# Reworking the PE warm-up matmuls (operands, counts and placement) in the last attention group, routing and expert start, and the order of the first expert row fetches

A Trainium2 kernel in raw Bass, reviewed for correctness before it was run.

## The reference

~~~python
import numpy as np
import jax
import jax.numpy as jnp
def _softmax(x, axis=-1):
    return jax.nn.softmax(x, axis=axis)
def _gelu(x):
    return jax.nn.gelu(x, approximate=True)
def _silu(x):
    return jax.nn.silu(x)
def _sigmoid(x):
    return jax.nn.sigmoid(x)
def _layernorm(x, axis=-1, eps=1e-05):
    m = jnp.mean(x, axis=axis, keepdims=True)
    v = jnp.var(x, axis=axis, keepdims=True)
    return (x - m) / jnp.sqrt(v + eps)
def _scatter_add(tgt, idx, src, axis=0):
    return tgt.at[idx].add(src)
def _segment_sum(src, seg, n):
    return jax.ops.segment_sum(src, seg, n)
kernel_name = 'mk_flamingo_gated_d1_seqx_r4_f23f47'
def setup_inputs(seed: int=0):
    np.random.seed(seed)
    _w = jnp.asarray
    def _rec_inputs():
        import jax
        import jax.numpy as jnp
        _rk = jax.random.key(seed)
        x = -0.0002928 + 1 * jax.random.normal(jax.random.fold_in(_rk, 1), (32, 112, 256), jnp.float32)
        _lenS = 112 - jax.random.randint(jax.random.fold_in(_rk, 7), (32,), 0, max(1, 112 // 4) + 1, jnp.int32)
        _lenS2 = 375 - jax.random.randint(jax.random.fold_in(_rk, 8), (32,), 0, max(1, 375 // 4) + 1, jnp.int32)
        _ctx_1024P = jax.random.normal(jax.random.fold_in(_rk, 11), (32, 16, 256), jnp.float32)
        _ctx_1024c = jax.random.dirichlet(jax.random.fold_in(_rk, 511), 0.3 * jnp.ones((16,), jnp.float32), (32, 375))
        _ctx_1024t = jnp.einsum('bsk,bkd->bsd', _ctx_1024c, _ctx_1024P)
        _ctx_1024t = _ctx_1024t * jax.lax.rsqrt(jnp.mean(jnp.square(_ctx_1024t)) + 1e-12) * 0.953939
        ctx_1024 = -1.39393e-06 + 0.999914 * (_ctx_1024t + 0.3 * jax.random.normal(jax.random.fold_in(_rk, 611), (32, 375, 256), jnp.float32))
        _g = jax.random.normal(jax.random.fold_in(_rk, 9001), (2, 1), jnp.float32)
        _g = jnp.sign(_g) * jnp.maximum(jnp.abs(_g), 1.0) + (_g == 0) * 1.0
        g_xattn = _g[0]
        g_ffn = _g[1]
        return (x, ctx_1024, g_xattn, g_ffn)
    x, ctx_1024, g_xattn, g_ffn = _rec_inputs()
    def _L0_xattn_setup():
        import jax, jax.numpy as jnp
        import numpy as np
        EMBED_DIM = 256
        NUM_HEADS = 16
        HEAD_DIM = EMBED_DIM // NUM_HEADS
        WINDOW = 128
        B, S_Q, S_K = (2, 512, 512)
        def apply_rope(x):
            Dh = x.shape[-1]
            half = Dh // 2
            pos = jnp.arange(x.shape[2], dtype=jnp.float32)
            inv_freq = 1.0 / 10000.0 ** (jnp.arange(0, half, dtype=jnp.float32) / half)
            ang = pos[:, None] * inv_freq[None, :]
            cos = jnp.cos(ang)[None, None, :, :].astype(x.dtype)
            sin = jnp.sin(ang)[None, None, :, :].astype(x.dtype)
            x1, x2 = (x[..., :half], x[..., half:])
            return jnp.concatenate([x1 * cos - x2 * sin, x1 * sin + x2 * cos], axis=-1)
        key = jax.random.key(seed)
        ks = jax.random.split(key, 11)
        scale = 1.0 / np.sqrt(EMBED_DIM)
        inp = {'query': jax.random.normal(ks[0], (B, S_Q, EMBED_DIM), jnp.float32), 'key': jax.random.normal(ks[1], (B, S_K, EMBED_DIM), jnp.float32), 'value': jax.random.normal(ks[2], (B, S_K, EMBED_DIM), jnp.float32), 'Wq': jax.random.normal(ks[3], (EMBED_DIM, EMBED_DIM), jnp.float32) * scale, 'bq': jnp.zeros((EMBED_DIM,), jnp.float32), 'Wk': jax.random.normal(ks[4], (EMBED_DIM, EMBED_DIM), jnp.float32) * scale, 'bk': jnp.zeros((EMBED_DIM,), jnp.float32), 'Wv': jax.random.normal(ks[5], (EMBED_DIM, EMBED_DIM), jnp.float32) * scale, 'bv': jnp.zeros((EMBED_DIM,), jnp.float32), 'Wo': jax.random.normal(ks[6], (EMBED_DIM, EMBED_DIM), jnp.float32) * scale, 'bo': jnp.zeros((EMBED_DIM,), jnp.float32)}
        return inp
    _L0_xattn_all = _L0_xattn_setup()
    _L0_xattn_in = {k: v for k, v in _L0_xattn_all.items() if k in ('Wq', 'bq', 'Wk', 'bk', 'Wv', 'bv', 'Wo', 'bo')}
    del _L0_xattn_all
    def _L0_ffn_setup():
        import jax, jax.numpy as jnp
        import numpy as np
        E, G, TOPK = (32, 16, 2)
        HID, INTER, A_INTER = (256, 512, 128)
        CAP_FACTOR = 1.25
        SCALE = 0.05
        def _stats(x):
            mean = x.mean(-1, keepdims=True)
            std = jnp.std(x, axis=-1, keepdims=True, ddof=1)
            mn = x.min(-1, keepdims=True)
            mx = x.max(-1, keepdims=True)
            l2 = jnp.linalg.norm(x, axis=-1, keepdims=True)
            sp = (jnp.abs(x) < 1e-06).astype(x.dtype).mean(-1, keepdims=True)
            return jnp.concatenate([mean, std, mn, mx, l2, sp], -1)
        key = jax.random.key(seed)
        ks = jax.random.split(key, 8)
        B, N = (4, 256)
        s = lambda k, shape, sc: jax.random.normal(k, shape, jnp.float32) * sc
        return {'x': jax.random.normal(ks[0], (B, N, HID), jnp.float32), 'r1_w': s(ks[1], (HID // 2, HID + 6), 0.02), 'r1_b': jnp.zeros((HID // 2,), jnp.float32), 'r2_w': s(ks[2], (E, HID // 2), 0.02), 'w_up': s(ks[3], (E, 2 * INTER, HID), 0.02), 'w_down': s(ks[4], (E, HID, INTER), 0.02), 'a_up': s(ks[5], (G, 2 * A_INTER, HID), 0.02), 'a_down': s(ks[6], (G, HID, A_INTER), 0.02)}
    _L0_ffn_all = _L0_ffn_setup()
    _L0_ffn_in = {k: v for k, v in _L0_ffn_all.items() if k in ('r1_w', 'r1_b', 'r2_w', 'w_up', 'w_down', 'a_up', 'a_down')}
    del _L0_ffn_all
    return {'x': x, 'ctx_1024': ctx_1024, 'g_xattn': g_xattn, 'g_ffn': g_ffn, 'L0_xattn_Wq': _L0_xattn_in['Wq'], 'L0_xattn_bq': _L0_xattn_in['bq'], 'L0_xattn_Wk': _L0_xattn_in['Wk'], 'L0_xattn_bk': _L0_xattn_in['bk'], 'L0_xattn_Wv': _L0_xattn_in['Wv'], 'L0_xattn_bv': _L0_xattn_in['bv'], 'L0_xattn_Wo': _L0_xattn_in['Wo'], 'L0_xattn_bo': _L0_xattn_in['bo'], 'L0_ffn_r1_w': _L0_ffn_in['r1_w'], 'L0_ffn_r1_b': _L0_ffn_in['r1_b'], 'L0_ffn_r2_w': _L0_ffn_in['r2_w'], 'L0_ffn_w_up': _L0_ffn_in['w_up'], 'L0_ffn_w_down': _L0_ffn_in['w_down'], 'L0_ffn_a_up': _L0_ffn_in['a_up'], 'L0_ffn_a_down': _L0_ffn_in['a_down']}
def reference(x, ctx_1024, g_xattn, g_ffn, L0_xattn_Wq, L0_xattn_bq, L0_xattn_Wk, L0_xattn_bk, L0_xattn_Wv, L0_xattn_bv, L0_xattn_Wo, L0_xattn_bo, L0_ffn_r1_w, L0_ffn_r1_b, L0_ffn_r2_w, L0_ffn_w_up, L0_ffn_w_down, L0_ffn_a_up, L0_ffn_a_down):
    import jax
    import jax.numpy as jnp
    def _L0_xattn_ref(query, key, value, Wq, bq, Wk, bk, Wv, bv, Wo, bo):
        import jax, jax.numpy as jnp
        import numpy as np
        EMBED_DIM = 256
        NUM_HEADS = 16
        HEAD_DIM = EMBED_DIM // NUM_HEADS
        WINDOW = 128
        B, S_Q, S_K = (2, 512, 512)
        def apply_rope(x):
            Dh = x.shape[-1]
            half = Dh // 2
            pos = jnp.arange(x.shape[2], dtype=jnp.float32)
            inv_freq = 1.0 / 10000.0 ** (jnp.arange(0, half, dtype=jnp.float32) / half)
            ang = pos[:, None] * inv_freq[None, :]
            cos = jnp.cos(ang)[None, None, :, :].astype(x.dtype)
            sin = jnp.sin(ang)[None, None, :, :].astype(x.dtype)
            x1, x2 = (x[..., :half], x[..., half:])
            return jnp.concatenate([x1 * cos - x2 * sin, x1 * sin + x2 * cos], axis=-1)
        Bq, Sq, D = query.shape
        Sk = key.shape[1]
        H, Dh = (NUM_HEADS, HEAD_DIM)
        def proj(x, W, b):
            return (x @ W.T + b).reshape(x.shape[0], x.shape[1], H, Dh).transpose(0, 2, 1, 3)
        q = apply_rope(proj(query, Wq, bq))
        k = apply_rope(proj(key, Wk, bk))
        v = proj(value, Wv, bv)
        q = q * Dh ** (-0.5)
        scores = jnp.einsum('bhqd,bhkd->bhqk', q, k)
        q_idx = jnp.arange(Sq)[:, None]
        kv_idx = jnp.arange(Sk)[None, :]
        rel = kv_idx - q_idx
        mask = (rel > 0) | (rel < -WINDOW)
        mask4 = mask[None, None, :, :]
        neg = jnp.finfo(scores.dtype).min
        scores = jnp.where(mask4, neg, scores)
        probs = jax.nn.softmax(scores, axis=-1)
        all_masked = jnp.all(mask4, axis=-1, keepdims=True)
        probs = jnp.where(all_masked, jnp.zeros((), probs.dtype), probs)
        out = jnp.einsum('bhqk,bhkd->bhqd', probs, v)
        out = out.transpose(0, 2, 1, 3).reshape(Bq, Sq, D)
        return out @ Wo.T + bo
    def _L0_ffn_ref(x, r1_w, r1_b, r2_w, w_up, w_down, a_up, a_down):
        import jax, jax.numpy as jnp
        import numpy as np
        E, G, TOPK = (32, 16, 2)
        HID, INTER, A_INTER = (256, 512, 128)
        CAP_FACTOR = 1.25
        SCALE = 0.05
        def _stats(x):
            mean = x.mean(-1, keepdims=True)
            std = jnp.std(x, axis=-1, keepdims=True, ddof=1)
            mn = x.min(-1, keepdims=True)
            mx = x.max(-1, keepdims=True)
            l2 = jnp.linalg.norm(x, axis=-1, keepdims=True)
            sp = (jnp.abs(x) < 1e-06).astype(x.dtype).mean(-1, keepdims=True)
            return jnp.concatenate([mean, std, mn, mx, l2, sp], -1)
        B, N, C = x.shape
        xf = x.reshape(-1, C)
        T = xf.shape[0]
        cap = int(CAP_FACTOR * T / E)
        ri = jnp.concatenate([xf, _stats(xf)], -1)
        h = jax.nn.gelu(ri @ r1_w.T + r1_b, approximate=False)
        probs = jax.nn.softmax(h @ r2_w.T, -1)
        topp, topi = jax.lax.top_k(probs, TOPK)
        wnorm = topp / topp.sum(-1, keepdims=True)
        eids = jnp.arange(E)
        hit = topi[..., None] == eids
        routed = hit.any(1)
        Wc = jnp.where(hit, wnorm[..., None], 0.0).sum(1)
        score = jnp.where(routed, probs, -jnp.inf)
        idx = jnp.argsort(-score, axis=0)[:cap].T
        valid = jnp.take_along_axis(routed.T, idx, 1)
        w = jnp.take_along_axis(Wc.T, idx, 1) * valid
        xe = xf[idx]
        up = jnp.einsum('eci,eji->ecj', xe, w_up)
        gate, upv = jnp.split(up, 2, axis=-1)
        hact = jax.nn.silu(gate) * upv
        ye = jnp.einsum('ecj,eoj->eco', hact, w_down)
        out = jnp.zeros((T, C), xf.dtype).at[idx.reshape(-1)].add((w[..., None] * ye).reshape(-1, C))
        Wmask = jnp.zeros((T, E), xf.dtype).at[idx, eids[:, None]].add(w)
        gw = SCALE * Wmask.reshape(T, G, E // G).sum(-1)
        aup = jnp.einsum('tc,gjc->tgj', xf, a_up)
        ag, av = jnp.split(aup, 2, axis=-1)
        ah = jax.nn.silu(ag) * av
        ay = jnp.einsum('tgj,goj->tgo', ah, a_down)
        out = out + jnp.einsum('tg,tgo->to', gw, ay)
        return out.reshape(B, N, C)
    x = x + jnp.tanh(g_xattn[0]) * _L0_xattn_ref(_layernorm(x, axis=-1), ctx_1024, ctx_1024, L0_xattn_Wq, L0_xattn_bq, L0_xattn_Wk, L0_xattn_bk, L0_xattn_Wv, L0_xattn_bv, L0_xattn_Wo, L0_xattn_bo)
    x = x + jnp.tanh(g_ffn[0]) * _L0_ffn_ref(_layernorm(x, axis=-1), L0_ffn_r1_w, L0_ffn_r1_b, L0_ffn_r2_w, L0_ffn_w_up, L0_ffn_w_down, L0_ffn_a_up, L0_ffn_a_down)
    return x
_drawn_inputs = setup_inputs
def setup_inputs(seed=0):
    import zlib
    import numpy as np
    out = dict(_drawn_inputs(seed))
    spreads = {'L0_xattn_bq': (0.0, 0.451),
     'L0_xattn_bk': (0.0, 0.8),
     'L0_xattn_bv': (0.0, 0.1),
     'L0_xattn_bo': (0.0, 0.1),
     'L0_ffn_r1_b': (0.0, 0.8)}
    factors = {'L0_ffn_r1_w': 6.894,
     'L0_ffn_r2_w': 6.897,
     'L0_ffn_w_up': 6.885,
     'L0_ffn_w_down': 6.885,
     'L0_ffn_a_up': 8.0,
     'L0_ffn_a_down': 8.0}
    for name, (base, spread) in spreads.items():
        noise = np.random.default_rng([zlib.crc32(name.encode()), seed]).standard_normal(out[name].shape)
        drawn = base * np.exp(spread * noise) if base else spread * noise
        out[name] = jnp.asarray(drawn.astype(out[name].dtype))
    for name, factor in factors.items():
        out[name] = (out[name] * factor).astype(out[name].dtype)
    return out
~~~

## The kernel before

This version passed the check below.

Parts that the change does not touch are left out, as marked.

~~~python
from contextlib import ExitStack
import numpy as np
import concourse.bass as bass
from concourse import mybir
F32 = mybir.dt.float32
BF16 = mybir.dt.bfloat16
I32 = mybir.dt.int32
ALU = mybir.AluOpType
ACT = mybir.ActivationFunctionType
X = mybir.AxisListType.X
NB, T, C = 32, 112, 256
NH, DH = 16, 16
WINDOW = 128
assert T <= WINDOW
GB = 4
NG = NB // GB
NT = GB * T
HU = 4
NU = NH // HU
GU = GB * NU
NE, NGRP, INTER, AINTER = 32, 16, 512, 128
HID = 128
NST = 6
QR = 32
assert GB * QR == 128
TOKENS = NB * T
CAP = int(1.25 * TOKENS / NE)
HC = CAP // 2
ROW = C + NE
FIND = 8
FINDS = -(-CAP // FIND)
PAD = FIND * FINDS
HALF = PAD // 2
WAKE = 8
assert HALF % FIND == 0 and HC <= HALF
NCH, CHB = 4, NB // 4
GROUP_OF = (4, 4, 8, 16)
LISTS = len(GROUP_OF)
FIRST_OF = [sum(GROUP_OF[:g]) for g in range(LISTS + 1)]
assert FIRST_OF[LISTS] == NE
LCH = [128 // n for n in GROUP_OF]
LT = [NB // n * T for n in LCH]
LIST_BANKS = (3, 6, 7, 2)
LAST_ROUNDS = {11: (0,), 12: (1,), 13: (2, 3)}
RANKS, FOUND_AHEAD = 4, 5
LIST_PARTS = RANKS + FINDS + 1
LIST_STEPS = {
    1: [(e, k) for e in (0, 1) for k in (2, 2, 3, 3, 4, 4, 4)],
    2: [(1, 4), (2, 4), (2, 4), (3, 2), (3, 3)] + [(3, 4)] * 4 + [(e, k) for e in (4, 5) for k in (2, 3, 3, 4, 4, 4, 4)],
    3: [(6, 4), (7, 4), (8, 4), (8, 4)] + [(e, k) for e in range(9, 13) for k in (2, 3, 4, 4, 4)]}
BASES_IN, PLACED_IN = {2: 2, 7: 3}, {2: 1, 6: 2, 14: 3}
LISTED = 16
STARTED = {1: RANKS + FOUND_AHEAD, 2: 0, 3: 0}
LIST_AT = [(at, g, STARTED[g] + n) for g, steps in LIST_STEPS.items() for n, at in enumerate(steps)]
assert all(STARTED[g] + len(steps) >= LIST_PARTS for g, steps in LIST_STEPS.items())
DIGITS, DBITS, ROUNDS, CANDS = 3, 10, 5, 3
TAKEN = 320
KEPT = CHB * T - TAKEN
WHOLE = "counts of up to 896 are whole in 16 bits"
WARM = 12
IDLE = {7: 24, 12: 7, 14: 2}
ABOVE, NOWHERE = float(2 << DBITS), float(3 << DBITS - 1)
KE = INTER // 128
KD = KE + 1
WE_COLS = 2 * 2 * INTER + KE * C
WA_COLS = 2 * 2 * AINTER + C
SCALE = 0.05
TAB = {}
_at = 0
for _name, _n in (("ident", 128), ("cos", T), ("sin", T), ("causal", T), ("parity", 2),
                  ("rev", NE), ("chunk", 128), ("seek", PAD), ("spare", 2), ("share", 1)):
    TAB[_name] = slice(_at, _at + _n)
    _at += _n
TAB_COLS = _at
TAB_FIRST = TAB["parity"].stop
def table():
    t = np.zeros((128, TAB_COLS), np.float32)
    t[:, TAB["ident"]] = np.eye(128)
    half = DH // 2
    freq = (1.0 / 10000.0 ** (np.arange(half, dtype=np.float32) / half)).astype(np.float32)
# ... lines 81 to 93 left out
STEPS_OF = [4 ** (ROUNDS - 1 - r) for r in range(ROUNDS)]
BOUND_COLS = (CANDS + 1) * ROUNDS + CANDS + 1
SRT_COLS = BOUND_COLS + 4 * ROUNDS
# ... lines 97 to 102 left out
LAYOUTS = sorted(set(GROUP_OF))
LAY, LAY_COLS = {}, 0
# ... lines 105 to 107 left out
PARTS_OF = [n // NCH for n in LCH]
REGROUP = sum(PARTS_OF)
WAY = {"regroup": [sum(PARTS_OF[:g]) for g in range(LISTS)], "spread": REGROUP,
       "chunk": {n: REGROUP + LISTS + 2 * i for i, n in enumerate(LAYOUTS)},
       "before": {n: REGROUP + LISTS + 2 * i + 1 for i, n in enumerate(LAYOUTS)}}
WAYS = REGROUP + LISTS + 2 * len(LAYOUTS)
# ... lines 114 to 155 left out
FRONT = [(0, "K", 0), (2, "K", 1), (3, "V", 0), (4, "X", 0), (5, "X", 1), (6, "Q", 0), (8, "Q", 1), (11, "V", 1)]
FRONT_FIRST = [(0, "K", 0), (1, "K", 1), (2, "V", 0), (4, "X", 0), (5, "X", 1), (6, "Q", 0), (7, "Q", 1), (9, "V", 1)]
ROTATE_FIRST = (0, 1, 6, 7)
WARM_FIRST = {("X", 1): 3, ("V", 1): 14}
LN1_FIRST, BIAS_FIRST = 0, 8
OUT = [(NU * b + 9, "O", b) for b in range(GB)]
ROUTE = [(GU + 10, "T", 0), (GU + 11, "T", 1), (GU + 14, "S", 0), (GU + 15, "H", 0)]
HIDDEN = ROUTE[-1][0] - GU
KINDS = (FRONT, OUT, ROUTE)
FIRST = (0, 0, 1)
STEPS = GU
TURN, WEIGH, DENOM, SUMS, ATT = 2, 5, 6, 7, 8
ROTATE = (1, 5, 7, 9)
EMPTIED = (0, 2)
# ... lines 170 to 172 left out
XF_STATS = {10: ("mean", "min"), 12: ("max", "zeros")}
SIZES = 9
LOGITS = {1: (0, 1), 3: (2, 3), 7: (4, 5), 20: (6,)}
EARLY_ROWS = (slice(0, 16), slice(16, 24), slice(24, 28))
SHIFTED, RAISED = (3, 7, 22), (4, 8, 22)
PARTS = 8
APART = 3e38
CHOOSE = {5: ((0, 0), (0, 1)), 7: ((0, 2),), 9: ((0, 3), (0, 4)), 15: ((0, 5), (1, 0), (1, 1)),
          16: ((0, 6), (0, 7)), 18: ((1, 2),), 19: ((1, 3),), 20: ((1, 4),), 22: ((1, 5),),
          29: ((1, 6), (1, 7)), 30: tuple((2, part) for part in range(PARTS))}
HIDDEN_ROWS, HIDDEN_BANK = 11, 1
TABLES = 13
SETUP = 2
# ... lines 186 to 202 left out
BS, BO, BM = (0, 1, 2, 3), 4, (5, 6, 7)
BANKS_FIRST = {("K", 0): BM[0], ("K", 1): BM[1], ("V", 0): BM[2], ("X", 0): BS[2], ("X", 1): BS[3],
# ... lines 205 to 207 left out
POOL_LINKS, DVE_LINKS = 22, 20
# ... lines 209 to 215 left out
def program(nc, d, ctx):
    def sb(name, shape, dt=F32):
        return ctx.enter_context(nc.sbuf_tensor(name, shape, dt))
    def sem(name):
        return ctx.enter_context(nc.semaphore(name))
# ... lines 221 to 236 left out
    pairs = [ctx.enter_context(nc.psum_tensor(f"pair{i}", [128, 2, 512], F32)) for i in range(2)]
    banks = [pairs[i // 2][:, i % 2, :] for i in range(4)]
    banks += [ctx.enter_context(nc.psum_tensor(f"bank{i}", [128, 512], F32)) for i in range(4, 8)]
    ARENA = 25440
    arena = sb("arena", [128, ARENA])
    used = [0]
    def take(parts, shape, dt=F32):
        n = int(np.prod(shape))
        words = n if dt in (F32, I32) else (n + 1) // 2
# ... lines 246 to 288 left out
    stt = we[1][0][:, 2 * NT:2 * NT + T]
    pcos = [we[1][1][:, i * NT:(i + 1) * NT] for i in range(2)]
    warm = we[1][0][0:T, 0:NT // 2]
    size = we[1][0][0:T, 3 * NT:3 * NT + GB * C].rearrange("p (b c) -> p b c", b=GB)
    used[0] = 0
    prb, w0, w1 = (take(T, [NB, NE]) for _ in range(3))
# ... lines 295 to 300 left out
    digit_bits = [take(128, [CHB * T], I32) for _ in range(DIGITS)]
    digit = [take(128, [CHB * T], F16) for _ in range(DIGITS)]
    live = [digit[0]] + [take(128, [CHB * T], F16) for _ in range(DIGITS - 1)]
    over = take(128, [CHB * T], F16)
    junk = [take(128, [CHB * T], F16) for _ in range(CANDS)]
    reached, scalar_cand = take(128, [CANDS + 1]), take(128, [2])
    cnt = take(128, [4], F16)
    found = take(128, [DIGITS])
    lay = take(128, [LAY_COLS])
    ways = take(128, [WAYS, 128], F16)
    bound, low = take(128, [2], F16), [take(128, [1]) for _ in range(2)]
    bound_of = take(128, [LISTS, 2])
    kept = [None] + [take(128, [LT[g]], F16) for g in range(1, LISTS)]
    ranks = [take(128, [max(LT)], BF16) for _ in range(4)]
    bases = take(128, [LISTS, 2])
# ... lines 316 to 325 left out
    yr = [take(HC, [2, C]) for _ in range(2)]
    fill = hpre[0:HC, 0:2 * ROW].rearrange("p (s c) -> p s c", s=2)
    zero = hpre[0:HC, 0:2 * C].rearrange("p (s c) -> p s c", s=2)
    s_tab, s_const, s_wv = sem("tables_in"), sem("weights_in"), sem("value_weights_in")
    s_q0 = sem("first_queries_roped")
# ... lines 331 to 356 left out
    GV = {}
# ... lines 358 to 369 left out
            eng.wait_ge(s, v)
    def rows_stored(eng):
        for s in (s_xout, s_xfc):
            eng.wait_ge(s, GV[s])
    def groups(eng_fori, body, chain=None, per_trip=0):
        body(-1, 1, True, False, False)
        body(0, 0, True, True, False)
        with eng_fori(0, (NG - 2) // 2) as i:
            if chain:
                chain.enter(i, per_trip)
            body(2 * i + 1, 1, True, True, True, i + 2)
            body(2 * i + 2, 0, True, True, True, i + 2)
            if chain:
                chain.leave((NG - 2) // 2)
        body(NG - 1, 1, False, True, True)
        body(NG, 0, False, False, True)
    def keep_warm(times, weights, data, bank=BS[0]):
        for _ in range(times):
            nc.tensor.matmul(banks[bank][0:T, 0:NT], weights, data, start=True, stop=True)
    PIECE = 512
    PIECES = WE_COLS // PIECE
    w_sem = [sem(f"expert_in{i}") for i in range(4)]
    a_sem = [sem("adapter_in0"), sem("adapter_in1")]
    s_xr = [sem(f"xr_in{i}") for i in range(4)]
    s_added = sem("rows_added")
    def load_expert(e, j):
        for i in range(PIECES):
            cols = slice(i * PIECE, (i + 1) * PIECE)
            nc.sync.dma_start(we[j // 2][j % 2][:, cols], d["w_experts"][e][:, cols]).then_inc(w_sem[j], 16)
    def load_adapter(p, slot):
        nc.sync.dma_start(wa[slot][:], d["w_adapters"][p]).then_inc(a_sem[slot], 16)
    def load_pair(p, slot):
        load_expert(2 * p, 2 * slot)
        load_adapter(p, slot)
        load_expert(2 * p + 1, 2 * slot + 1)
    s_lg, s_sub, s_e = sem("logits_ready"), sem("logits_shifted"), sem("exp_of_logits")
    s_dig, s_scr, s_set = sem("digits_in"), sem("scores_by_token"), sem("scores_turned")
# ... lines 407 to 415 left out
    EARLY = (NG - 1) * GB
    assert EARLY_ROWS[-1].stop == EARLY
    LATE = slice(EARLY, NB)
# ... lines 419 to 424 left out
    def routing_scalar(act):
# ... lines 426 to 443 left out
        for g in range(1, LISTS):
            nc.scalar.copy(kept[g], list_bank(g)).then_inc(s_second, 1)
    def logits(pe, rows, bank, start=0):
        for b in range(rows.start, rows.stop):
            pe.wait_ge(s_mf[2], FIRST[2] + len(ROUTE) * (b // GB + 1))
            at = start + (b - rows.start) * NE
            last = nc.tensor.matmul(banks[bank][0:T, at:at + NE], hpre[:, b * T:(b + 1) * T], r2t[:],
                                    start=True, stop=True)
        last.then_inc(s_lg, 1)
    def routing_tensor(pe):
        logits(pe, LATE, BS[0])
        for j in range(CHB):
            if j % GB == 0:
                pe.wait_ge(s_scr, j // GB + 1)
            last = nc.tensor.transpose(banks[2 + j // GB][:, (j % GB) * T:(j % GB + 1) * T],
                                       sc_flat[:, j * 128:(j + 1) * 128], ident[0:T, 0:T])
            if j % GB == GB - 1:
                last.then_inc(s_set, 1)
        pe.wait_ge(s_cand, 1)
        for r in range(DIGITS * ROUNDS):
            nc.tensor.matmul(banks[4][:, 0:CANDS + 1], same, needed, start=True, stop=False)
            if r in LAST_ROUNDS:
                pe.wait_ge(s_lay, 16 * 2)
                pe.wait_ge(s_live, 1)
                for g in LAST_ROUNDS[r]:
                    for h in range(PARTS_OF[g]):
                        last = nc.tensor.matmul(list_bank(g), ways[:, WAY["regroup"][g] + h, :],
                                                live[DIGITS - 1][:, h * LT[g]:(h + 1) * LT[g]],
                                                start=(h == 0), stop=(h == PARTS_OF[g] - 1))
                last.then_inc(s_regrouped, 1)
            pe.wait_ge(s_cnt, 2 * r + 2)
            nc.tensor.matmul(banks[4][:, 0:CANDS], same, cnt[:, 0:CANDS], start=False, stop=False)
            nc.tensor.matmul(banks[4][:, 1:2], half, cnt[:, 3:4], start=False, stop=True).then_inc(s_tot, 1)
            pe.wait_ge(s_cand, r // ROUNDS * (ROUNDS + 1) + r % ROUNDS + 2)
        pe.wait_ge(s_bound, 1)
        for g in range(LISTS):
            out = banks[4][:, 8:10] if g == 0 else banks[5][:, 2 * g - 2:2 * g]
            last = nc.tensor.matmul(out, ways[:, WAY["spread"] + g, :], bound, start=True, stop=True)
            if g in (0, LISTS - 1):
                last.then_inc(s_spread, 1)
        list_bases(pe, 0, banks[4][:, 16:18])
        pe.wait_ge(s_second, LISTS - 1)
        for h in range(2):
            if h == 1:
                pe.wait_ge(s_wake, 1)
                keep_warm(3, ident[0:T, 0:T], tab[0:T, 0:NT])
            pe.wait_ge(s_found, h + 1)
            place_rows(0, h, banks[5 + h][0:HC, 0:GROUP_OF[0]])
    def list_bank(g):
        return banks[LIST_BANKS[g]][:, 0:LT[g]]
    def place_rows(g, h, out):
        nc.tensor.matmul(out, row_id[g][:, h * HC:(h + 1) * HC], lay[:, LAY[GROUP_OF[g]][0]],
                         start=True, stop=True).then_inc(s_placed, 1)
    def list_bases(pe, g, out):
        pe.wait_ge(s_counted, g + 1)
        n = GROUP_OF[g]
        nc.tensor.matmul(out, ways[:, WAY["before"][n], :], counts[:, g, 1:3], start=True, stop=False)
        nc.tensor.matmul(out, ways[:, WAY["chunk"][n], :], counts[:, g, 0:2], start=False, stop=True).then_inc(s_base, 1)
    over_b = lambda a, n: a.unsqueeze(1).to_broadcast([T, n, NE])
    over_e = lambda a: a.unsqueeze(2).to_broadcast([T, a.shape[1], NE])
    def shift_logits(dve, link, rows, bank, count, start=0):
        n = rows.stop - rows.start
        dve.wait_ge(s_lg, count)
        lg = banks[bank][0:T, start:start + n * NE].rearrange("p (b e) -> p b e", e=NE)
        link(nc.vector.tensor_reduce(col[0][:, rows], lg, X, ALU.max))
        link(nc.vector.tensor_tensor(w0[:, rows, :], lg, over_e(col[0][:, rows]), ALU.subtract))
        dve.sem_inc(s_sub, 1)
    def choose(dve, link, rows, part, count):
# ... lines 512 to 528 left out
        elif part == 4:
            link(nc.vector.scalar_tensor_tensor(u, v, APART, over_b(tab[0:T, TAB["rev"]], n), ALU.mult, ALU.add))
        elif part == 6:
            link(nc.vector.tensor_tensor(v, u, second(key8), ALU.is_ge))
# ... lines 533 to 550 left out
    def search_setup(link):
        nc.vector.memset(counts[:, :, 0], 0.0)
        for j, n in enumerate((CAP, CAP - NCH * TAKEN // 2, 2 * CAP - TOKENS, -1)):
            nc.vector.memset(needed[:, j:j + 1], -n / NCH)
        nc.vector.tensor_copy(same, tab[:, TAB["chunk"]])
        nc.vector.tensor_scalar(half, tab[:, TAB["chunk"]], 0.5, None, ALU.mult)
        for g in range(LISTS):
            nc.vector.tensor_copy(place[g][:, LT[g]:], tab[:, TAB["seek"]])
        link(nc.vector.tensor_scalar(shift, tab[:, TAB["seek"]], -1.0, None, ALU.add))
    def routing_vector(dve, link):
        shift_logits(dve, link, LATE, BS[0], NG)
# ... lines 562 to 678 left out
    def list_slots(dve, g, h, rows):
        dve.wait_ge(s_placed, h + 1 if g == 0 else 2 * g + 2)
        return nc.vector.tensor_scalar(slot_row[:, h, FIRST_OF[g]:FIRST_OF[g + 1]], rows, tab[0:HC, TAB["spare"]][:, h:h + 1], None,
                                       ALU.add)
    s_xet, s_xrt, s_up, s_th, s_hh, s_yt, s_yts, s_yw, s_yr = (sem(n) for n in (
# ... lines 684 to 686 left out
    LAST = NE - 4
# ... lines 688 to 694 left out
    def experts_pool(pool):
        attention_done(pool)
        pool.wait_ge(s_wout, 16)
        pool.wait_ge(s_fo, 16 * 2)
        def fetch(e, h):
            nc.gpsimd.indirect_dma_start(xr[e % 4][:, h, :], None, d["rows"], bass.IndirectOffsetOnAxis(
                ap=slot_row[:, h, e:e + 1], axis=0)).then_inc(s_xr[e % 4], 16)
        def add(e):
            wait(pool, s_added, 32 * e)
            plain(pool)
            pool.wait_ge(s_yr, e + 1)
            plain(pool)
            for h in range(2):
                if e == NE - 1 and h == 1:
                    pool.wait_ge(s_yr, NE + 1)
                nc.gpsimd.indirect_dma_start(d["out"], bass.IndirectOffsetOnAxis(
                    ap=slot_row[:, h, e:e + 1], axis=0), yr[e % 2][:, h, :], None,
                    compute_op=ALU.add).then_inc(s_added, 16)
        for h in range(2):
            pool.wait_ge(s_slot, h + 1)
            for e in range(3):
                fetch(e, h)
        for h in range(2):
            fetch(3, h)
        for e in range(NE):
            add(e)
            if e + 3 in FIRST_OF[1:LISTS]:
                pool.wait_ge(s_slot, 2 + FIRST_OF.index(e + 3))
            if e and e + 3 < NE:
                fetch(e + 3, 0)
                fetch(e + 3, 1)
        pool.wait_ge(s_added, 32 * NE)
    def experts_scalar(act):
        def rows_turned(e, j):
            act.wait_ge(s_xrt, e + 1)
            nc.scalar.copy(xet[j % 2].rearrange("p c t -> p (c t)"), banks[4][:, 0:2 * CAP]).then_inc(s_xet, 1)
        def expert(e, j, last):
            for k in range(KD):
                n, m = KD * e + k, KD * j + k
                act.wait_ge(s_up, n + 1)
                wait(act, s_gs, n - 1)
                nc.scalar.activation(th[m % 2], banks[m % 4][:, 0:CAP], ACT.Tanh, scale=0.5).then_inc(s_th, 1)
# ... lines 737 to 749 left out
    def experts_vector(dve, link):
# ... lines 751 to 783 left out
        for e in range(LISTED):
            expert(e, e % 4, e == 0, True)
        with nc.vector.Fori(LISTED // 4, NE // 4) as i:
            for j in range(4):
                expert(4 * i + j, j, False)
        turned(NE - 1, 3, True)
    def experts_tensor(pe):
        def turn_rows(e, j, loads):
            pe.wait_ge(s_xr[j], 32 * loads)
            wait(pe, s_xet, e)
            for c in range(2):
                for h in range(2):
                    last = nc.tensor.transpose(banks[4][:, c * CAP + h * HC:c * CAP + (h + 1) * HC],
                                               xr[j][:, h, c * 128:(c + 1) * 128], ident[0:HC, 0:HC])
            last.then_inc(s_xrt, 1)
        def up(e, j, k):
# ... lines 800 to 802 left out
            for part in range(2):
                for c in range(2):
                    col0 = c * 2 * width + part * width + at
                    last = nc.tensor.matmul(banks[m % 4][:, part * CAP:(part + 1) * CAP], w[:, col0:col0 + 128],
                                            xet[j % 2][:, c, :], start=(c == 0), stop=(c == 1))
            last.then_inc(s_up, 1)
        def down(e, j, k):
# ... lines 810 to 813 left out
            for o in range(2):
                last = nc.tensor.matmul(banks[5][:, o * CAP:(o + 1) * CAP], w[:, col0 + o * 128:col0 + (o + 1) * 128],
                                        hh[j % 2][:, k, :], start=(k == 0 and o == 0), stop=(k == KD - 1 and o == 1))
            if k == KD - 1:
                last.then_inc(s_yt, 1)
        def turn_back(e, j):
# ... lines 820 to 823 left out
            for h in range(2):
                for o in range(2):
                    last = nc.tensor.transpose(banks[7][0:HC, h * C + o * 128:h * C + (o + 1) * 128],
                                               yt[j % 2][:, o, h * HC:(h + 1) * HC], ident)
            last.then_inc(s_yw, 1)
        def later_lists(e):
# ... lines 830 to 840 left out
                pe.wait_ge(w_sem[j], 16 * PIECES * loads)
                if j % 2 == 0:
                    pe.wait_ge(a_sem[j // 2], 16 * loads)
                pe.wait_ge(s_xet, e + 1)
                for k in range(KD):
                    up(e, j, k)
                    if listing and k == 2:
                        later_lists(e)
                    if k == 0 and not (first and j == 0):
                        turn_back(e - 1, (j - 1) % 4)
                    if k >= 2:
                        down(e, j, k - 2)
                if j < 3:
                    turn_rows(e + 1, j + 1, loads)
                elif not last_four:
                    turn_rows(e + 1, 0, loads + 1)
                down(e, j, KD - 2)
                down(e, j, KD - 1)
        pe.wait_ge(s_slot, 2)
        keep_warm(1, ident[0:T, 0:T], tab[0:T, 0:NT])
        list_bases(pe, 1, banks[7][:, 0:2])
        keep_warm(3, ident[0:T, 0:T], tab[0:T, 0:NT])
        turn_rows(0, 0, 1)
        for i in range(LISTED // 4):
            four(i, i + 1, i == 0, False, True)
        with nc.tensor.Fori(LISTED // 4, NE // 4 - 1) as i:
            four(i, i + 1, False, False)
        four(NE // 4 - 1, NE // 4, False, True)
        turn_back(NE - 1, 3)
    @block.sync
    def _(sp):
        nc.sync.dma_start(ctxt[0], d["ctx"][0]).then_inc(s_ctx[0], 16)
        nc.sync.dma_start(xin, x_rows[:, 0:GB, :]).then_inc(s_xin, 16)
        nc.sync.dma_start(wq, d["wq"]).then_inc(s_wq, 16)
        nc.sync.dma_start(wv, d["wv"]).then_inc(s_wv, 16)
        for dst, name in ((wo, "wo"), (r1t, "r1t"), (r1s, "r1s"), (r1b, "r1b"), (r2t[:], "r2t")):
            nc.sync.dma_start(dst, d[name]).then_inc(s_const, 16)
        def fill_slots():
            sp.wait_ge(s_filled, 1)
            nc.sync.dma_start(d["rows"][TOKENS:TOKENS + CAP, :].rearrange("(s p) c -> p s c", p=HC),
# ... lines 881 to 917 left out
    def _(pool):
        link = Chain(pool, s_pool)
        nc.gpsimd.memset(hpre[0:HC, 0:2 * ROW], 0.0).then_inc(s_filled, 1)
        nc.gpsimd.memset(st, 0.0).then_inc(s_stz, 1)
        nc.gpsimd.memset(half_pow[:, 0:4], -0.5)
# ... lines 923 to 936 left out
        def rope(n, par, z):
            wait(pool, s_rot, 4 * n + z + 1)
            link(nc.gpsimd.tensor_tensor(prot[z % 2].rearrange("p (b t) -> p b t", b=GB),
                                         prot[z % 2].rearrange("p (b t) -> p b t", b=GB),
                                         tab[:, TAB["sin"]].unsqueeze(1).to_broadcast([128, GB, T]), ALU.mult))
            if z < 2:
                wait(pool, s_kz, GB * (n - 1))
# ... lines 944 to 948 left out
        def spread(n, par, b):
# ... lines 950 to 952 left out
            signal(pool, nc.gpsimd.tensor_tensor(
                kz[b % 2], kt[par][:, :, b * T:(b + 1) * T].unsqueeze(2).to_broadcast([128, 2, 2, T]),
                tab[:, TAB["parity"]].unsqueeze(1).unsqueeze(3).to_broadcast([128, 2, 2, T]),
                ALU.mult), s_kz, GB * n + b + 1)
        def ln2_rstd(r):
# ... lines 958 to 1001 left out
    def _(act):
        nc.scalar.dma_start(wk, d["wk"]).then_inc(s_wk, 16)
        nc.scalar.dma_start(bqk, d["bqk"]).then_inc(s_bqk, 16)
        nc.scalar.dma_start(gates[:, 0:2], d["gates"].partition_broadcast(128)).then_inc(s_gl, 16)
        nc.scalar.dma_start(tab[:, 0:TAB_FIRST], d["table"][:, 0:TAB_FIRST]).then_inc(s_tab, 16)
        nc.scalar.dma_start(gbo, d["bo"].partition_broadcast(T)).then_inc(s_bo, 16)
        nc.scalar.dma_start(bvb, d["bv"].partition_broadcast(T)).then_inc(s_const, 16)
        nc.scalar.dma_start(tab[:, TAB_FIRST:], d["table"][:, TAB_FIRST:]).then_inc(s_const, 16)
        act.wait_ge(s_gl, 16)
        nc.scalar.activation(gates[:, 0:2], gates[:, 0:2], ACT.Tanh).then_inc(s_gate, 1)
        act.wait_ge(s_gate, 2)
        def item(q, par, kind, what, j, n, first, tail):
# ... lines 1014 to 1036 left out
            elif what == "S":
                nc.scalar.activation(stt, src[:, 0:T], ACT.Copy, scale=tab[:, TAB["share"]]).then_inc(s_xft, 1)
                act.wait_ge(s_xft, 3 * q + 3)
                act.sem_inc(s_mf[kind], 1)
# ... lines 1041 to 1053 left out
        def group(g, par, front, own, prev, _=1):
            for s in range(STEPS):
                for back, u in unit_at(s, TURN, own, prev):
                    if u % 2 == 1:
                        wait(act, s_ptr, GU * (g - back) + u + 1)
                        wait(act, s_pv, GU // 2 * (g - back) + u // 2 - 1)
                        nc.scalar.copy(prt[u % 4].rearrange("p a b -> p (a b)"),
                                       banks[BS[u % 4]][0:T, 0:HU * T]).then_inc(s_pte[1], 1)
                items(g, par, s, front, own, prev, True)
                if own:
# ... lines 1064 to 1074 left out
                for back, u in unit_at(s, DENOM, own, prev):
                    if u % NU == 0:
                        wait(act, s_rden, GB * (g - back) + u // NU + 1)
                        nc.scalar.copy(rdenx.rearrange("p (h d) -> p h d", h=NH),
                                       rden.unsqueeze(2).to_broadcast([T, NH, DH])).then_inc(s_rdx, 1)
                for back, u in unit_at(s, SUMS, own, prev):
                    if u % NU == 0:
# ... lines 1082 to 1102 left out
    def _(dve):
# ... lines 1104 to 1134 left out
        def rotate_first(z, some):
# ... lines 1136 to 1148 left out
            last.then_inc(s_rope if some.stop == GB else s_q0, 1)
        def values(q, par, j, kind, n, bank):
            wait(dve, s_m[kind], len(KINDS[kind]) * q + n + 1)
            wait(dve, s_pv, GU // 2 * (q - 1))
# ... lines 1153 to 1208 left out
        def group(g, par, front, own, prev, _=1):
            for s in range(STEPS):
# ... lines 1211 to 1220 left out
                if own and s % 2 == 0:
                    wait(dve, s_s, GU * g + s + 2)
                    nc.vector.tensor_reduce(nmx[s // 2 % 2], pairs[s // 2 % 2][0:T, :, 0:HU * T].rearrange(
                        "p u (h k) -> p u h k", h=HU), X, ALU.max, negate=True).then_inc(s_mx, 1)
                for back, u in unit_at(s, TURN, own, prev):
                    if u % 2 == 0:
                        wait(dve, s_ptr, GU * (g - back) + u + 1)
                        wait(dve, s_pv, GU // 2 * (g - back) + u // 2 - 1)
                        nc.vector.tensor_copy(prt[u % 4].rearrange("p a b -> p (a b)"),
                                              banks[BS[u % 4]][0:T, 0:HU * T]).then_inc(s_pte[0], 1)
                for lag in range(2):
                    for kind, back, what, j, n in at_step(s, EMPTIED[lag], front, own, prev):
# ... lines 1233 to 1285 left out
        dve.wait_ge(s_tab, 16)
        nc.vector.tensor_copy(identb, tab[0:T, TAB["ident"]][:, 0:T]).then_inc(s_setup, 1)
        nc.vector.tensor_copy(causalb, tab[0:T, TAB["causal"]]).then_inc(s_setup, 1)
        groups(nc.vector.Fori, group, link, DVE_LINKS)
        routing_vector(dve, link)
        experts_vector(dve, link)
    @block.tensor
    def _(pe):
# ... lines 1294 to 1296 left out
        def item(q, par, loads, kind, what, j, n, first, tail, between):
# ... lines 1298 to 1312 left out
            elif what in "KQ":
# ... lines 1314 to 1318 left out
                for c in range(2):
                    last = nc.tensor.matmul(out[:, 0:NT], w[:, c, j * 128:(j + 1) * 128], src[:, c, :],
                                            start=(c == 0), stop=(c == 1))
            elif what == "O":
                wait(pe, s_att, GB * q + j + 1)
                for c in range(2):
                    last = nc.tensor.matmul(out[0:T, 0:C], attt[:, c, :], wo[:, c, :],
                                            start=(c == 0), stop=(c == 1))
            elif what == "V":
                pe.wait_ge(s_ctx[par], 16 * loads)
                for h in range(2):
                    for c in range(2):
                        last = nc.tensor.matmul(out[0:T, h * C:(h + 1) * C],
                                                ctxt[par][:, c, (2 * j + h) * T:(2 * j + h + 1) * T], wv[:, c, :],
                                                start=(c == 0), stop=(c == 1))
            elif what == "S":
                wait(pe, s_st, q + 1)
                wait(pe, s_mv3, q + 1)
                wait(pe, s_zc, q + 1)
                last = nc.tensor.transpose(out[:, 0:T], st.rearrange("p b n -> p (b n)"), ident[0:T, 0:T])
            elif what == "H":
                wait(pe, s_xft, 3 * (q + 1))
# ... lines 1341 to 1345 left out
                for b in range(GB):
                    last = nc.tensor.matmul(out[:, b * T:(b + 1) * T], r1s[:, b, :], stt, start=False, stop=(b == GB - 1))
            last.then_inc(s_m[kind], 1)
        def scores(g, par, s, prev):
# ... lines 1350 to 1356 left out
            for i in range(2):
                wait(pe, s_pte[i], GU // 2 * g + s // 2 - 1)
                nc.tensor.matmul(banks[BS[(s + i) % 4]][0:T, 0:HU * T], identb,
                                 causalb.unsqueeze(1).to_broadcast([T, HU, T]), start=True, stop=False)
            for t in range(2):
                for i in range(2):
                    rows = slice(32 * (k + i), 32 * (k + i) + 32)
                    last = nc.tensor.matmul(banks[BS[(s + i) % 4]][0:T, 2 * t * T:2 * (t + 1) * T],
                                            qt[par][rows, t, b * T:(b + 1) * T], kz[b % 2][rows, t, :, :],
                                            start=False, stop=(t == 1))
                    if t == 1:
                        last.then_inc(s_s, 1)
        def turn(q, u):
            wait(pe, s_exp, GU * q + u + 1)
            for j in range(HU):
                last = nc.tensor.transpose(banks[BS[u % 4]][0:T, j * T:(j + 1) * T], pr[u % 2][:, j, :],
                                           ident[0:T, 0:T])
            last.then_inc(s_ptr, 1)
        def weigh(q, par, u):
# ... lines 1376 to 1380 left out
            for i in range(2):
                wait(pe, s_pte[i], GU // 2 * q + u // 2 + 1)
            for j in range(HU):
                for i in range(2):
                    h = head_of(k + i, j)
                    rows = slice(32 * (k + i), 32 * (k + i) + 32)
                    last = nc.tensor.matmul(
                        banks[BO][rows, j // 2 * T:(j // 2 + 1) * T],
                        vx[par][:, b * (NH // 2) + h // 2, 2 * (j % 2):2 * (j % 2) + 2, :].rearrange("p a d -> p (a d)"),
                        prt[(u + i) % 4][:, j, :], start=(j % 2 == 0), stop=(j % 2 == 1))
            last.then_inc(s_pv, 1)
        def turn_sums(q, b):
            wait(pe, s_rdx, GB * q + b + 1)
            for c in range(2):
                last = nc.tensor.transpose(banks[BO][:, (2 + c) * T:(3 + c) * T], rdenx[:, c * 128:(c + 1) * 128],
                                           ident[0:T, 0:T])
            last.then_inc(s_rt, 1)
        def sums(g, own, prev, s):
            for back, u in unit_at(s, SUMS, own, prev):
                if u % NU == 0:
                    turn_sums(g - back, u // NU)
        def early_logits(early):
            if early == 0:
                pe.wait_ge(s_mf[0], len(FRONT) * NG)
            elif early == GB:
                pe.wait_ge(s_sub, 1)
            elif early == NG - 2:
                pe.wait_ge(s_sub, 2)
            logits(pe, slice(early * GB, (early + 1) * GB), BM[0], early % GB * GB * NE)
        def group(g, par, front, own, prev, loads=1):
            for s in range(STEPS):
                if own and s % 2 == 0:
                    scores(g, par, s, prev)
                for back, u in unit_at(s, TURN, own, prev):
                    turn(g - back, u)
                for back, u in unit_at(s, WEIGH, own, prev):
                    if u % 2 == 0:
                        weigh(g - back, (par + back) % 2, u)
                for kind, back, what, j, n in at_step(s, 0, front, own, prev):
                    if front and not own and j == 0 and what in "XQV":
                        if what == "X":
                            pe.wait_ge(s_tab, 16)
                        elif what == "Q":
                            pe.wait_ge(s_wq, 16)
                        else:
                            pe.wait_ge(s_wv, 16)
                    item(g - back, (par + back) % 2, loads, kind, what, j, n, front and not own, not front and not own,
                         lambda: sums(g, own, prev, s))
                    if front and not own and what == "V" and j == 1:
                        pe.wait_ge(s_const, 16 * 7)
                        pe.wait_ge(s_setup, 6)
                    if not own and not prev:
                        keep_warm(WARM_FIRST.get((what, j), 0), ones_like[:, 0:T], ones_like)
                if not front and own:
                    for early in LOGITS.get(s, ()):
                        early_logits(early)
                if s != HIDDEN or not prev:
                    sums(g, own, prev, s)
                if not front and not own:
                    for early in LOGITS.get(s + STEPS, ()):
                        early_logits(early)
                    if s == HIDDEN_ROWS:
                        pe.wait_ge(s_xft, 3 * (NG - 1) + 2)
                        pe.wait_ge(s_pte[HIDDEN_BANK], GU // 2 * NG)
                        hidden_rows(banks[BS[HIDDEN_BANK]])
                if not own and prev and s in IDLE:
                    keep_warm(IDLE[s], identb, causalb.unsqueeze(1).to_broadcast([T, HU, T]))
        pe.wait_ge(s_setup, 1)
        ones_like = warm.bitcast(BF16)
        keep_warm(WARM, ones_like[:, 0:T], ones_like)
        pe.wait_ge(s_wk, 16)
        pe.sem_inc(s_mf[2], FIRST[2])
        groups(nc.tensor.Fori, group)
        routing_tensor(pe)
        experts_tensor(pe)
def kernel(**inputs):
    import concourse.bacc as bacc
    from concourse.bass_utils import run_bass_kernel_spmd
    a = {n: np.asarray(v) for n, v in inputs.items()}
    halves = lambda w: np.ascontiguousarray(w.T.reshape(2, 128, -1).transpose(1, 0, 2))
    up = a["L0_ffn_w_up"].transpose(0, 2, 1).reshape(NE, 2, 128, 2 * INTER).transpose(0, 2, 1, 3).reshape(NE, 128, -1)
    down = a["L0_ffn_w_down"].transpose(0, 2, 1).reshape(NE, KE, 128, C).transpose(0, 2, 1, 3).reshape(NE, 128, -1)
    aup = a["L0_ffn_a_up"].transpose(0, 2, 1).reshape(NGRP, 2, 128, 2 * AINTER).transpose(0, 2, 1, 3)
    adown = a["L0_ffn_a_down"].transpose(0, 2, 1)
    r1 = a["L0_ffn_r1_w"]
    ctx_t = a["ctx_1024"][:, :T].transpose(2, 0, 1).reshape(2, 128, NG, NT).transpose(2, 1, 0, 3)
    arrays = {
        "x": a["x"].reshape(TOKENS, C),
# ... lines 1469 to 1483 left out
    d = {n[:-3]: nc.dram_tensor(n, v.shape, mybir.dt.from_np(v.dtype), kind="ExternalInput").ap()
         for n, v in arrays.items()}
    d["out"] = nc.dram_tensor("rows_out", (TOKENS + CAP, C), F32, kind="ExternalOutput").ap()
    d["rows"] = nc.dram_tensor("rows", (TOKENS + CAP, ROW), F32).ap()
# ... lines 1488 to 1491 left out
~~~

## The change

The filler matmuls that keep TensorE busy while it waits should load the whole 128x128 array, so they move from 112-row operands to `ident`/`tab` and to the 16-bit pair `same`/`unread`. The idle schedule of the last group is retuned, with one more burst at step 10. One filler in the expert start moves ahead of the slot wait. The pool queue now fetches both halves of experts 0 and 1 first, and completes experts 2 and 3 one after the other.

~~~diff
--- before.py
+++ after.py
@@ -57,9 +57,9 @@
 TAKEN = 320
 KEPT = CHB * T - TAKEN
 WHOLE = "counts of up to 896 are whole in 16 bits"
 WARM = 12
-IDLE = {7: 24, 12: 7, 14: 2}
+IDLE = {7: 28, 10: 3, 12: 7, 14: 2}
 ABOVE, NOWHERE = float(2 << DBITS), float(3 << DBITS - 1)
 KE = INTER // 128
 KD = KE + 1
 WE_COLS = 2 * 2 * INTER + KE * C
@@ -384,9 +384,9 @@
         body(NG - 1, 1, False, True, True)
         body(NG, 0, False, False, True)
     def keep_warm(times, weights, data, bank=BS[0]):
         for _ in range(times):
-            nc.tensor.matmul(banks[bank][0:T, 0:NT], weights, data, start=True, stop=True)
+            nc.tensor.matmul(banks[bank][0:weights.shape[1], 0:NT], weights, data, start=True, stop=True)
     PIECE = 512
     PIECES = WE_COLS // PIECE
     w_sem = [sem(f"expert_in{i}") for i in range(4)]
     a_sem = [sem("adapter_in0"), sem("adapter_in1")]
@@ -485,9 +485,9 @@
         pe.wait_ge(s_second, LISTS - 1)
         for h in range(2):
             if h == 1:
                 pe.wait_ge(s_wake, 1)
-                keep_warm(3, ident[0:T, 0:T], tab[0:T, 0:NT])
+                keep_warm(2, ident, tab[:, 0:NT])
             pe.wait_ge(s_found, h + 1)
             place_rows(0, h, banks[5 + h][0:HC, 0:GROUP_OF[0]])
     def list_bank(g):
         return banks[LIST_BANKS[g]][:, 0:LT[g]]
@@ -711,12 +711,13 @@
                     ap=slot_row[:, h, e:e + 1], axis=0), yr[e % 2][:, h, :], None,
                     compute_op=ALU.add).then_inc(s_added, 16)
         for h in range(2):
             pool.wait_ge(s_slot, h + 1)
-            for e in range(3):
+            for e in range(2):
                 fetch(e, h)
-        for h in range(2):
-            fetch(3, h)
+        for e in range(2, 4):
+            for h in range(2):
+                fetch(e, h)
         for e in range(NE):
             add(e)
             if e + 3 in FIRST_OF[1:LISTS]:
                 pool.wait_ge(s_slot, 2 + FIRST_OF.index(e + 3))
@@ -855,12 +856,12 @@
                 elif not last_four:
                     turn_rows(e + 1, 0, loads + 1)
                 down(e, j, KD - 2)
                 down(e, j, KD - 1)
+        keep_warm(1, ident, tab[:, 0:NT])
         pe.wait_ge(s_slot, 2)
-        keep_warm(1, ident[0:T, 0:T], tab[0:T, 0:NT])
         list_bases(pe, 1, banks[7][:, 0:2])
-        keep_warm(3, ident[0:T, 0:T], tab[0:T, 0:NT])
+        keep_warm(1, ident, tab[:, 0:NT])
         turn_rows(0, 0, 1)
         for i in range(LISTED // 4):
             four(i, i + 1, i == 0, False, True)
         with nc.tensor.Fori(LISTED // 4, NE // 4 - 1) as i:
@@ -1406,8 +1407,9 @@
                 pe.wait_ge(s_sub, 1)
             elif early == NG - 2:
                 pe.wait_ge(s_sub, 2)
             logits(pe, slice(early * GB, (early + 1) * GB), BM[0], early % GB * GB * NE)
+        unread = hpre[:, 0:NT // 2].bitcast(F16)
         def group(g, par, front, own, prev, loads=1):
             for s in range(STEPS):
                 if own and s % 2 == 0:
                     scores(g, par, s, prev)
@@ -1443,9 +1445,9 @@
                         pe.wait_ge(s_xft, 3 * (NG - 1) + 2)
                         pe.wait_ge(s_pte[HIDDEN_BANK], GU // 2 * NG)
                         hidden_rows(banks[BS[HIDDEN_BANK]])
                 if not own and prev and s in IDLE:
-                    keep_warm(IDLE[s], identb, causalb.unsqueeze(1).to_broadcast([T, HU, T]))
+                    keep_warm(IDLE[s], same, unread)
         pe.wait_ge(s_setup, 1)
         ones_like = warm.bitcast(BF16)
         keep_warm(WARM, ones_like[:, 0:T], ones_like)
         pe.wait_ge(s_wk, 16)
~~~

## The check

The check is the build for the chip, then a run in the instruction-level simulator with its race detector on. The run must end, and the outputs must be finite and agree with the reference within bounds. The ways it can end:

A. it passes
B. a data race: two accesses to the same memory (SBUF, PSUM or DRAM) that nothing orders, a PSUM bank conflict among them
C. a semaphore race: a wait that different increments can meet, or an increment or clear that is not ordered with a wait and can change what the wait sees
D. deadlock or hang: instructions wait on each other for ever, whether the build finds the cycle, the simulator stops, or the run times out
E. NaN or inf turns up in an output or on the way
F. wrong values: finite, but they differ from the reference by more than the check allows
G. a read of memory that was never written or still holds another tile's data, or an access out of bounds
H. the build refuses the kernel: no space, an operand or instruction that the hardware rules do not allow, or a check of the builder such as low-precision accumulation
I. the chip stops the program with an error

## The review, before the run

**Operand values of the new fillers (least trusted).** `unread = hpre[:, 0:NT // 2].bitcast(F16)` views 224 fp32 columns as 448 fp16 columns. `hpre` holds fp32: its slices feed the fp32 `rows` and `out` arrays through HWDGE DMAs, and NT//2 columns must become NT.

By the last group, columns 0:224 hold the hidden activations of batch rows 0 and 1, which `logits` reads at `b * T`.
- The high half of an fp32 word is harmless. An all-ones fp16 exponent there would need a magnitude near 2^121.
- The low half is 16 mantissa bits, close to random. Its five fp16 exponent bits are all ones about once in 32.
- 128 x 224 = 28672 low halves give about 900 inf or NaN operands.

`same` is a 0/1 chunk matrix, and 0 x inf and 0 x NaN are both NaN. Each affected column therefore becomes non-finite across the 128 output partitions of bank 0. The earlier operands, `identb` and `causalb`, were real bf16 tables, and `ones_like` is a setup-time fill, so this hazard is new. It starts at the first `keep_warm(IDLE[s], same, unread)`, at step 7.

The garbage should not reach the output. Bank 0 is next written by `logits(pe, LATE, BS[0])` with `start=True`, and only those columns are read. Later `up` also opens with `start=(c == 0)`. The PSUM page of the Trainium skill says such a matmul overwrites rather than adds. The outcome therefore depends on whether the simulator rejects non-finite values in an instruction or only in outputs.

**Ordering of `same`.** DVE writes it in `search_setup`, whose call is not shown; `SETUP = 2` suggests step 2 of one of the last two groups. Before step 7 of the last group, PE runs item O for b=3 (21 - 16 = step 5), which waits on `s_att`. The matching attention step is 12 + 8 - 16 = 4. If DVE signals it, as its PSUM operand suggests, the copy comes earlier on the same in-order queue. This is probably ordered, but it is unproven from the visible lines.

**Ordering of `hpre`.** PE already waited on `s_mf[2]` for group 0 in the early logits. Late H items write other columns. No visible later writer touches 0:224.

**Bank 0 in the last group.** `prt` evacuations of bank 0 finish before `weigh` passes `s_pte` for u=14 at step 3. `hidden_rows` uses bank 1 and early logits use BM[0], which is bank 5. The new step-10 burst follows item T0. If T0 used bank 0, this burst could collide with its evacuation. Growing from 112 to 128 partitions stays in the quadrant 96–127, so no new bank-quadrant is touched.

**Routing and expert fillers.** `ident` is 128x128, and `tab[:, 0:448]` lies inside `TAB_FIRST` = 466, which is loaded under `s_tab`. The table starts from zeros on all 128 rows. Output goes to bank 0, while `place_rows` uses 5 and 6 and `list_bases` uses 4 and 7 for lists 0 and 1. Moving one filler before `pe.wait_ge(s_slot, 2)` crosses no visible bank-0 reader, and the `s_wake` filler already wrote that bank.

**Shape and dtype.** `weights.shape[1]` is 112 for `ones_like[:, 0:T]`, as before, and 128 for `ident` and `same`. 448 fp32 columns fit one bank. Both filler operands are fp16.

**Fetch order.** Each of experts 0–3 still gets two fetches of 16, so `pe.wait_ge(s_xr[j], 32 * loads)` is met. Half 1 is fetched only after `s_slot` reaches 2, and all four experts belong to list 0. The `xr` slots are distinct.

**Semaphores.** Fillers neither wait nor increment, no wait was added and no increment was removed, so no new deadlock appears.

Chances: A 0.37, B 0.07, C 0.01, D 0.01, E 0.46, F 0.02, G 0.04, H 0.02, I 0.00.

Forecast: E

## The result

The version produced NaN or inf.

~~~text
NonfiniteError: hpre has 929 nan elements, 1.6200474330357144%
~~~

## The repair

A later version passed the same check. Against the failing version:

~~~diff
--- before.py
+++ after.py
@@ -1402,19 +1402,18 @@
                     turn_sums(g - back, u // NU)
         def early_logits(early):
             if early == 0:
                 pe.wait_ge(s_mf[0], len(FRONT) * NG)
             elif early == GB:
                 pe.wait_ge(s_sub, 1)
             elif early == NG - 2:
                 pe.wait_ge(s_sub, 2)
             logits(pe, slice(early * GB, (early + 1) * GB), BM[0], early % GB * GB * NE)
-        unread = hpre[:, 0:NT // 2].bitcast(F16)
         def group(g, par, front, own, prev, loads=1):
             for s in range(STEPS):
                 if own and s % 2 == 0:
                     scores(g, par, s, prev)
                 for back, u in unit_at(s, TURN, own, prev):
                     turn(g - back, u)
                 for back, u in unit_at(s, WEIGH, own, prev):
                     if u % 2 == 0:
                         weigh(g - back, (par + back) % 2, u)
@@ -1440,19 +1439,19 @@
                     sums(g, own, prev, s)
                 if not front and not own:
                     for early in LOGITS.get(s + STEPS, ()):
                         early_logits(early)
                     if s == HIDDEN_ROWS:
                         pe.wait_ge(s_xft, 3 * (NG - 1) + 2)
                         pe.wait_ge(s_pte[HIDDEN_BANK], GU // 2 * NG)
                         hidden_rows(banks[BS[HIDDEN_BANK]])
                 if not own and prev and s in IDLE:
-                    keep_warm(IDLE[s], same, unread)
+                    keep_warm(IDLE[s], same, same[:, 0:T].unsqueeze(1).to_broadcast([128, HU, T]))
         pe.wait_ge(s_setup, 1)
         ones_like = warm.bitcast(BF16)
         keep_warm(WARM, ones_like[:, 0:T], ones_like)
         pe.wait_ge(s_wk, 16)
         pe.sem_inc(s_mf[2], FIRST[2])
         groups(nc.tensor.Fori, group)
         routing_tensor(pe)
         experts_tensor(pe)
 def kernel(**inputs):
~~~

## Which parts matter

Each of these was run through the same check:

- only the part of the repair at lines 1449 to 1449 (from `keep_warm(IDLE[s], same, unread)`) of the failing version: passed the check

## Why

The fault is the pair `unread = hpre[:, 0:NT // 2].bitcast(F16)` and `keep_warm(IDLE[s], same, unread)`. The fillers of the `IDLE` bursts use a 16-bit moving operand of 448 columns, and the change took it from memory that holds fp32 numbers. NT is 4 x 112 = 448, so 224 fp32 columns become 448 fp16 columns.

The tool's figures identify that operand. 929 elements at 1.6200474330357144% means 57344 elements in all, which is 128 x 448, the exact size of `unread`. The message names `hpre`, so the complaint is about the operand read, not about PSUM or an output.

Each fp32 word splits into two fp16 values.
- The high half holds the sign, the eight exponent bits and seven mantissa bits. Read as fp16, it is inf or NaN only for magnitudes from 2^121 up or for an fp32 inf or NaN.
- The low half is 16 mantissa bits. If these are close to random, all five fp16 exponent bits are set once in 32.

There are 28672 low halves, and 28672 / 32 = 896. The count of 929 is about one standard deviation (roughly 30) above that. It also argues against never-written memory: a region filled with NaN would show a far larger share, not 1.6%. The figures fit ordinary finite fp32 data in those columns of `hpre`, with the reinterpretation alone producing the NaN.

In code order, the first use is the `IDLE` burst at step 7 of the last group, where `own` is false and `prev` is true. The same bytes serve the bursts at steps 10, 12 and 14. The message gives no instruction or step, so which burst was stopped is not settled. Nor is it shown whether the 929 include infinities.

The repair passes `same[:, 0:T].unsqueeze(1).to_broadcast([128, HU, T])`. This is already a 16-bit tensor, is a copy of the chunk table and so finite, and has 4 x 112 = 448 columns. The run with only line 1449 replaced passed, so that line decides. Deleting the `unread` definition is tidying: a view that no instruction reads does nothing.

This is a cure, not a silenced check. The filler's product is discarded, and now neither its operand nor bank 0 receives non-finite values.

The other edits stay in the passing version: the new `IDLE` counts, the 128-row outputs, the moved filler in the expert start and the new fetch order. None of them causes this failure.

## On a chip

Probably only the checker objects: the filler would leave NaN in bank 0, but the visible users of that bank, `logits(pe, LATE, BS[0])` with `start=True` and `up` with `start=(c == 0)`, overwrite the columns that are later read. This rests on the code and on the PSUM page of the Trainium skill, which says that a first matmul overwrites the data instead of adding to it. Lines left out could read the bank, and no chip run is shown.

## The review in hindsight

The review was right and named the exact mechanism. The deciding step was to ask what numbers the reinterpreted bytes would hold: "The low half is 16 mantissa bits, close to random. Its five fp16 exponent bits are all ones about once in 32." From 128 x 224 low halves it predicted "about 900 inf or NaN operands", and the tool counted 929.

It also separated two questions that are easily merged. One is whether the garbage reaches an output, which it argued against from `start=True`. The other is whether the simulator objects to a non-finite operand by itself, which it left open and which probably explains much of the 0.37 kept for a pass. The result answers the second question: the message names `hpre`, the operand.

The doubts about ordering of `same` and about bank 0 at the new step-10 burst were not borne out. Both remain in the passing version.

## What to carry to other kernels

When a filler or dummy instruction borrows live memory through a bitcast, work out what the bytes mean in the new dtype. The low halves of finite fp32 words whose low mantissa bits are close to random, read as fp16, give NaN or inf about once in 32. A result that nobody reads does not excuse its operands, because this check stopped on the operand. Take the operand from a tensor that is already finite in the dtype the instruction uses, as the repair did with `same`.
